# A change to a kernel

A Trainium2 kernel in Tile. Each change is traced through the code before it is run; then its result is given, and at the end why.

## The inputs

The reference program's inputs, by name, type and shape:

~~~text
x: float32 [8, 100, 1024]
ctx_2048: float32 [8, 722, 1024]
L0_attn_Wq: float32 [1024, 1024]
L0_attn_Wk: float32 [1024, 1024]
L0_attn_Wv: float32 [1024, 2048]
L0_attn_Wg: float32 [1024, 2048]
L0_attn_Wo: float32 [2048, 1024]
L0_attn_g_norm_weight: float32 [256]
L0_xattn_wq: float32 [1024, 2048]
L0_xattn_wk: float32 [1024, 512]
L0_xattn_wv: float32 [1024, 512]
L0_xattn_wo: float32 [2048, 1024]
L0_xattn_wk_ctx: float32 [1024, 512]
L0_xattn_wv_ctx: float32 [1024, 512]
L0_xattn_q_norm_w: float32 [128]
L0_xattn_k_norm_w: float32 [128]
L0_ffn_w_gate: float32 [4096, 1024]
L0_ffn_w_up: float32 [4096, 1024]
L0_ffn_w_down: float32 [1024, 4096]
~~~

## The kernel

This version passes the check below.

~~~python
import math
import concourse.bass as bass
import concourse.tile as tile
from concourse import bass_isa, mybir
from concourse.masks import make_identity
from concourse._compat import with_exitstack
F32 = mybir.dt.float32
FR = mybir.dt.float32r
AF = mybir.ActivationFunctionType
ALU = mybir.AluOpType
PSUM = bass.MemoryType.PSUM
DRAM = bass.MemoryType.DRAM
RED = bass_isa.ReduceOp
P = 128
B, T, D = 8, 100, 1024
NB = 4
N = NB * T
KT = D // P
QT = KT // 2
SC, SH = 722, 362
SN = [SH, SC - SH]
NC = 7
ORDER = (6, 5, 0, 1, 2, 3, 4)
C5 = SC - 5 * P
R6 = SC + T - 6 * P
T6 = T - R6
N6 = 4 * R6
NH1 = 8
NKV = 4
NHID = 32
UNITS = NHID // 2
NEG = -1.0e30
LN_EXP = "natural_log_exp_and_others"
@with_exitstack
def decoder_layer(ctx, tc, xT, cT, w1, wo1, w2, wo2, wc, w3, wd, gw, qw, kw, trig, dec, mask, out):
    nc = tc.nc
    def sbuf(name, bufs, side=None):
        return tc.tile_pool(name=name, bufs=bufs, side=side, reuse_waits="tile")
    cp = ctx.enter_context(sbuf("const", 1))
    wp = ctx.enter_context(sbuf("wp", 1))
    dr = ctx.enter_context(tc.tile_pool(name="dr", bufs=1, space=DRAM))
    ps = ctx.enter_context(tc.tile_pool(name="ps", bufs=1, space=PSUM))
    banks = {"a": 3, "s": 4, "v": 1}
    def bank(tag):
        return ps.tile([P, 512], F32, tag=tag, name=tag, bufs=banks[tag])
    def f32(ap):
        return ap.bitcast(F32)
    def bt(ap):
        return ap.rearrange("p (b t) -> p b t", b=NB)
    def split(dst, src):
        split2(dst[:, 0], dst[:, 1], src)
    def split2(hi, lo, src):
        nc.scalar.copy(hi, src)
        nc.vector.tensor_tensor(lo, src, f32(hi), ALU.subtract)
    def load_w(src, w=None, parts=1):
        st = wp.tile([P, KT * P], F32, tag="wst", name="wst", bufs=3)
        if w is None:
            w = wp.tile([P, 2, KT * P], FR, tag="w", name="w", bufs=4)
        for i in range(parts):
            c = slice(i * KT * P // parts, (i + 1) * KT * P // parts)
            nc.sync.dma_start(out=st[:, c], in_=src[:, c])
            split(w[:, :, c], st[:, c])
        return w
    def load_ws(i):
        w = wp.tile([P, 2, KT * P], FR, tag="w", name="w", bufs=4)
        nc.sync.dma_start(out=f32(w), in_=f32(wcd[i]))
        return w
    def mm3(acc, lh, ll, rh, rl, start, stop, chain=False):
        nc.tensor.matmul(acc, lh, rh, start=start, stop=False, skip_group_check=chain)
        nc.tensor.matmul(acc, lh, rl, start=False, stop=False, skip_group_check=chain)
        nc.tensor.matmul(acc, ll, rh, start=False, stop=stop, skip_group_check=chain)
    def mmw(acc, w, k, rh, rl, start, stop):
        c = slice(k * P, (k + 1) * P)
        mm3(acc, w[:, 0, c], w[:, 1, c], rh, rl, start, stop)
    turn = [0]
    def acc_tag():
        turn[0] += 1
        return "as"[turn[0] % 2]
    def proj(w, z, n=N, tag="a"):
        acc = bank(tag)[:, :n]
        for k in range(KT):
            t = z[k // QT]
            mmw(acc, w, k, t[:, 0, k % QT, :n], t[:, 1, k % QT, :n], k == 0, k == KT - 1)
        return acc
    def ln_exp():
        tc.keep_in_program_order(nc.scalar.preload_act_table_set(LN_EXP))
    def inv_root(pool, ss, eps, n=N, pin=False):
        r = pool.tile([P, n], F32, tag="r0", name="r0")
        ln = nc.scalar.activation(r, ss, AF.Ln, bias=eps)
        if pin:
            tc.keep_in_program_order(ln)
        nc.scalar.activation(r, r, AF.Exp, scale=-0.5)
        q = pool.tile([P, n], F32, tag="r1", name="r1")
        nc.scalar.activation(q, r, AF.Square)
        nc.vector.scalar_tensor_tensor(q, ss, eps, q, ALU.add, ALU.mult)
        nc.vector.scalar_tensor_tensor(q, q, 3.0, r, ALU.subtract, ALU.mult)
        return q
    def all_red(pool, x, tag, op=RED.add):
        y = pool.tile([P, N], F32, tag=tag, name=tag)
        nc.gpsimd.partition_all_reduce(y, x, P, op)
        return y
    def rope(pool, acc, cosw, sinw, tag="t1", op=ALU.add):
        t1 = pool.tile([P, N], F32, tag=tag, name=tag)
        t2 = pool.tile([P, N], F32, tag="t2", name="t2")
        h = P // 2
        nc.scalar.copy(t2[0:h], acc[h:P])
        nc.scalar.copy(t2[h:P], acc[0:h])
        nc.vector.tensor_tensor(bt(t1), bt(acc), cosw[:, None, :].to_broadcast([P, NB, T]), ALU.mult)
        nc.vector.tensor_tensor(bt(t2), bt(t2), sinw[:, None, :].to_broadcast([P, NB, T]), ALU.mult)
        nc.vector.tensor_tensor(t1, t1, t2, op)
        return t1
    def tokens_first(pool, acc, copied=True):
        vt = acc
        if copied:
            vt = pool.tile([P, N], F32, tag="vt", name="vt", bufs=1)
            nc.scalar.copy(vt, acc)
        tr = bank("s")
        for b in range(NB):
            nc.tensor.transpose(tr[0:T, b * P:(b + 1) * P], vt[:, b * T:(b + 1) * T], ident)
        return tr[0:T]
    o1d = dr.tile([NH1, P, 2, 2, 2, N], FR, name="o1d")
    qd = dr.tile([NKV, 4, P, B, 2, T], FR, name="qd")
    kd = dr.tile([NKV, P, B, 2, T], FR, name="kd")
    vd = dr.tile([NKV, T, B, 2, P], FR, name="vd")
    o2d = dr.tile([B, P, NKV, 4, 2, T], FR, name="o2d")
    zd = dr.tile([2, P, KT, N], F32, name="zd")
    zd2 = dr.tile([2, P, KT, N], F32, name="zd2")
    wcd = dr.tile([2 * NKV, P, 2, KT * P], FR, name="wcd")
    hd = dr.tile([QT - 1, 7, P, 2, QT, N], FR, name="hd")
    h3d = dr.tile([4, P, 2, QT, N], FR, name="h3d")
    bp = ctx.enter_context(sbuf("big", 2 * KT // QT))
    def big(shape):
        return bp.tile(shape, FR, tag="big", name="big")
    ident = cp.tile([P, P], F32, name="ident")
    make_identity(nc, ident)
    onem = cp.tile([P, P], F32, name="onem")
    nc.vector.memset(onem, 1.0 / D)
    onem7 = cp.tile([P, P], F32, name="onem7")
    nc.vector.memset(onem7, 1.0 / (D - P))
    def const(v, name):
        t = cp.tile([P, 1], F32, name=name)
        nc.vector.memset(t, v)
        return t
    eps_ln = const(1e-5, "eps_ln")
    eps_o = const(256e-5, "eps_o")
    eps_k = const(128e-6, "eps_k")
    rks = []
    for i in range(2):
        rk = cp.tile([P, 6], F32, name=f"rk{i}")
        nc.vector.memset(rk, 1.0)
        rks.append(rk)
    msk = cp.tile([P, 2, T], F32, name="msk")
    wts = cp.tile([P, 4], F32, name="wts")
    gws = cp.tile([P, 2], F32, name="gws")
    kws = cp.tile([P, 1], F32, name="kws")
    tq = cp.tile([P, 2, T], F32, name="tq")
    tk = cp.tile([P, 2, T], F32, name="tk")
    def load_constants(p, trg):
        dcy = p.tile([T, NH1, T], F32, name="dcy", bufs=1)
        nc.sync.dma_start(out=dcy, in_=dec)
        nc.sync.dma_start(out=msk, in_=mask)
        nc.sync.dma_start(out=wts[:, 0:2], in_=gw)
        nc.sync.dma_start(out=wts[:, 2:3], in_=qw)
        nc.sync.dma_start(out=wts[:, 3:4], in_=kw)
        nc.vector.tensor_scalar(gws, wts[:, 0:2], -8.0, None, ALU.mult)
        nc.vector.tensor_scalar(kws, wts[:, 3:4], -0.5 * math.sqrt(P), None, ALU.mult)
        nc.vector.tensor_scalar(tq, trg[:, 2:4], wts[:, 2:3], None, ALU.mult)
        nc.vector.tensor_scalar(tk, trg[:, 2:4], wts[:, 3:4], None, ALU.mult)
        for t in (tq, tk):
            sw = p.tile([P, T], F32, tag="vt", name="sw", bufs=1)
            nc.vector.tensor_copy(sw, t[:, 1])
            nc.vector.tensor_copy(t[0:P // 2, 1], sw[P // 2:P])
            nc.vector.tensor_copy(t[P // 2:P, 1], sw[0:P // 2])
        return dcy
    def out_proj(half, w, load_o, res, yp, ybufs, p, make_z, dst, after=None):
        og = load_o(half)
        y = yp.tile([P, KT, N], F32, tag="y", name="y", bufs=ybufs)
        s1 = p.tile([P, N], F32, tag="s1", name="s1", bufs=2)
        first = 4 if half == 0 else 1
        for ms in [range(first)] + [[m] for m in range(first, KT)]:
            if half == 1 and KT - 1 in ms:
                early = norm_early(y, s1, p)
            accs = [bank(("aaasaaaa", "sssaaass")[half][m])[:, :N] for m in ms]
            for c in range(2):
                for m, acc in zip(ms, accs):
                    wt = load_w(w[m, c])
                    for k in range(KT):
                        kt = c * KT + k
                        rh, rl = og(kt)
                        a = acc if len(rh.shape) == 2 else bt(acc)
                        mmw(a, wt, k, rh, rl, kt == 0, kt == 2 * KT - 1)
            for m, acc in zip(ms, accs):
                rs = yp.tile([P, N], F32, tag="rs", name="rs", bufs=2)
                nc.sync.dma_start(out=rs, in_=res[half, :, m])
                if half == 1 and m == KT - 1:
                    nc.vector.tensor_tensor(rs, rs, early[0], ALU.subtract)
                nc.vector.tensor_tensor(y[:, m], acc, rs, ALU.add)
                if half == 0 or m < KT - 1:
                    add_up(s1, y, m)
        z = make_z(half)
        if half == 0:
            scaled(y, norm_root(y, s1, p), lambda m: dst[half, :, m], z)
        else:
            norm_more(y, early, p, KT - 1)
            norm_late(y, early, p, lambda m: dst[half, :, m], z)
        if after is not None:
            after(half, y)
        return z
    def add_up(s1, y, m):
        if m > 0:
            nc.vector.tensor_tensor(s1, y[:, 0] if m == 1 else s1, y[:, m], ALU.add)
    def squares(y, p, ms):
        s2 = None
        for m in ms:
            sq = p.tile([P, y.shape[2]], F32, tag="sq", name="sq", bufs=2)
            nc.scalar.activation(sq, y[:, m], AF.Square)
            if s2 is None:
                s2 = sq
            else:
                s3 = p.tile([P, y.shape[2]], F32, tag="s2", name="s2", bufs=2)
                nc.vector.tensor_tensor(s3, s2, sq, ALU.add)
                s2 = s3
        return s2
    def scaled(y, r, dst, z=None):
        for m in range(KT):
            nc.vector.scalar_tensor_tensor(y[:, m], y[:, m], -0.5, r, ALU.mult, ALU.mult)
            if z is not None:
                split(z[m // QT][:, :, m % QT], y[:, m])
            nc.sync.dma_start(out=dst(m), in_=y[:, m])
    def norm_root(y, s1, p):
        n = y.shape[2]
        mean = bank("s")[:, :n]
        nc.tensor.matmul(mean, onem, s1, start=True, stop=True)
        for m in range(KT):
            nc.vector.tensor_tensor(y[:, m], y[:, m], mean, ALU.subtract)
        var = bank("v")[:, :n]
        nc.tensor.matmul(var, onem, squares(y, p, range(KT)), start=True, stop=True)
        vs = p.tile([P, n], F32, tag="vs", name="vs")
        nc.scalar.copy(vs, var)
        return inv_root(p, vs, eps_ln, n)
    def norm_early(y, s1, p, first=KT - 1):
        n = y.shape[2]
        mean = bank("s")[:, :n]
        nc.tensor.matmul(mean, onem7, s1, start=True, stop=True)
        f = (KT - 1) / first
        for m in range(first):
            nc.vector.scalar_tensor_tensor(y[:, m], mean, -f, y[:, m], ALU.mult, ALU.add)
        var, delta = bank("v")[:, :n], bank("s")[:, :n]
        nc.tensor.matmul(var, onem, squares(y, p, range(first)), start=True, stop=False, skip_group_check=True)
        return mean, var, f, delta, first
    def norm_more(y, early, p, m):
        _, var, _, delta, first = early
        nc.tensor.matmul(delta, onem, y[:, m], start=m == first, stop=m == KT - 1, skip_group_check=True)
        nc.tensor.matmul(var, onem, squares(y, p, [m]), start=False, stop=m == KT - 1, skip_group_check=True)
    def norm_late(y, early, p, dst, z=None):
        _, var, _, delta, _ = early
        n = y.shape[2]
        vs = p.tile([P, n], F32, tag="vs", name="vs")
        nc.scalar.activation(vs, delta, AF.Square)
        nc.vector.tensor_tensor(vs, var, vs, ALU.subtract)
        r = inv_root(p, vs, eps_ln, n)
        for m in range(KT):
            nc.vector.tensor_tensor(y[:, m], y[:, m], delta, ALU.subtract)
        scaled(y, r, dst, z)
    H = QT * P
    def load_raw(src):
        st = wp.tile([P, KT * P], F32, tag="wst", name="wst", bufs=3)
        if isinstance(src, list):
            for i, s in enumerate(src):
                nc.sync.dma_start(out=st[:, i * H:(i + 1) * H].rearrange("p (u c) -> p u c", u=QT), in_=s)
        else:
            nc.sync.dma_start(out=st, in_=src)
        return st
    def w_split(src, w=None):
        if w is None:
            w = wp.tile([P, 2, KT * P], FR, tag="w", name="w", bufs=4)
        split(w, src)
        return w
    def seven(pool, src0, src1, zb, tags, temp=None, got=None, into=None):
        r0, r1 = load_raw(src0), load_raw(src1)
        a11, a12, a21, a22 = r0[:, :H], r0[:, H:], r1[:, :H], r1[:, H:]
        x, y, z = (bank(t)[:, :N] for t in tags)
        def prod(acc, wt, b, start=True, stop=True):
            t, c = wt
            for k in range(QT):
                e = slice(c * H + k * P, c * H + (k + 1) * P)
                mm3(acc, t[:, 0, e], t[:, 1, e], zb[b][:, 0, k], zb[b][:, 1, k],
                    start and k == 0, stop and k == QT - 1, True)
        def first(acc, name):
            with tc.high_priority():
                if into is not None:
                    nc.vector.tensor_tensor(into[name], acc, into[name], ALU.add)
                    return None
                t = temp()
                nc.scalar.copy(t, acc)
            return t
        def rest(t, acc, name):
            with tc.high_priority():
                t = t if into is None else into[name]
                nc.vector.tensor_tensor(t, acc, t, ALU.add)
            if got is not None:
                got(name, t)
        ta = w_split(r0)
        v = pool.tile([P, 2 * H], F32, tag="ws", name="ws", bufs=1)
        nc.vector.tensor_tensor(v[:, :H], a21, a22, ALU.add)
        nc.vector.tensor_tensor(a21, a11, a21, ALU.subtract)
        nc.vector.tensor_tensor(a11, v[:, :H], a11, ALU.subtract)
        nc.vector.tensor_tensor(v[:, H:], a12, a11, ALU.subtract)
        yield
        prod(x, (ta, 0), "b11")
        p1 = first(x, "c11")
        td = pool.tile([P, 2, H], FR, tag="wd", name="wd", bufs=1)
        split(td, a11)
        yield
        prod(z, (ta, 1), "b21")
        rest(p1, z, "c11")
        tb = w_split(r1)
        yield
        prod(x, (td, 0), "t2", start=False)
        u2 = first(x, "c21")
        yield
        prod(y, (tb, 0), "t3")
        p7 = first(y, "c22")
        tv = w_split(v)
        yield
        prod(x, (tv, 0), "t1", start=False)
        rest(p7, x, "c22")
        yield
        prod(y, (tb, 1), "t4", start=False)
        rest(u2, y, "c21")
        yield
        prod(x, (tv, 1), "b22", start=False)
        if into is not None:
            rest(None, x, "c12")
        else:
            got("c12", x)
    def in_turn(units):
        at = sorted((7 * i + 2 * j, i) for i in range(len(units)) for j in range(-1, 7))
        started = {}
        for _, i in at:
            make, then = units[i]
            if i not in started:
                started[i] = make()
            try:
                next(started[i])
            except StopIteration:
                then()
    with sbuf("l1", 2) as p:
        def temp():
            return p.tile([P, N], F32, tag="tp", name="tp", bufs=10)
        zb = {}
        for half in range(2):
            for j in (1, 2):
                zb["b%d%d" % (j, half + 1)] = big([P, 2, QT, N])
            if half == 0:
                w0 = load_w(w1[0, 0], parts=4)
            for k in range(KT):
                xs = temp()
                nc.sync.dma_start(out=xs, in_=xT[half, :, k])
                split(zb["b%d%d" % (k // QT + 1, half + 1)][:, :, k % QT], xs)
            if half == 0:
                wk0 = load_w(w1[0, 1])
                trg = p.tile([P, 4, T], F32, name="trg", bufs=1)
                nc.sync.dma_start(out=trg, in_=trig)
        x = [[zb["b11"], zb["b21"]], [zb["b12"], zb["b22"]]]
        dcy = load_constants(p, trg)
        def mixed(k):
            if k == 0:
                for name in ("t1", "t2", "t3"):
                    zb[name] = p.tile([P, 2, QT, N], FR, tag="zt", name=name, bufs=3)
            r = {}
            for name, half, kk in (("b11", 0, k), ("b12", 1, k), ("b21", 0, QT + k), ("b22", 1, QT + k)):
                r[name] = temp()
                nc.sync.dma_start(out=r[name], in_=xT[half, :, kk])
            r["t3"] = temp()
            for name, dst, a, b in (("t3", "t3", "b22", "b12"), ("t1", "b12", "b12", "b11"),
                                    ("t2", "b22", "b22", "b12"), ("t4", "b21", "b21", "b22")):
                nc.vector.tensor_tensor(r[dst], r[a], r[b], ALU.subtract)
                if name == "t4":
                    r4.append(r[dst])
                else:
                    split(zb[name][:, :, k], r[dst])
        r4 = []
        HB = ((0, 0), (1, 1), (0, 1), (1, 0))
        qk, v, oo, ss = {}, {}, {}, {}
        def of_qk(half, i, acc):
            qk[half, i] = rope(p, acc, trg[:, 2 * i], trg[:, 2 * i + 1], f"qk{i}", ALU.subtract)
        def of_v(half, blk, acc, copied):
            tr = tokens_first(p, acc, copied)
            v[half, blk] = p.tile([T, NB * P], F32, tag=f"v{blk}", name="vv")
            nc.scalar.copy(v[half, blk], tr)
        def core(h):
            for half in range(2):
                q, k = qk[half, 0], qk[half, 1]
                pf = p.tile([T, NB, T], F32, tag="pf", name="pf")
                s = bt(bank("v")[0:T, :N])
                for b in range(NB):
                    e = slice(b * T, (b + 1) * T)
                    nc.tensor.matmul(s[:, b], k[:, e], q[:, e], start=True, stop=True)
                nc.vector.tensor_tensor(pf, s, dcy[:, h, None, :].to_broadcast([T, NB, T]), ALU.mult)
                ot = p.tile([P, 2, N], F32, tag="ot", name="ot")
                sq = p.tile([P, 2, N], F32, tag="sq", name="sq", bufs=1)
                for blk in range(2):
                    vv = v[half, blk]
                    o = bank("s")[:, :N]
                    for b in range(NB):
                        nc.tensor.matmul(bt(o)[:, b], vv[:, b * P:(b + 1) * P], pf[:, b], start=True, stop=True)
                    nc.scalar.activation(ot[:, blk], o, AF.Copy, scale=gws[:, blk:blk + 1])
                    nc.scalar.activation(sq[:, blk], o, AF.Square)
                nc.vector.tensor_tensor(sq[:, 0], sq[:, 0], sq[:, 1], ALU.add)
                oo[half], ss[half] = ot, all_red(p, sq[:, 0], "ss")
            w = wp.tile([P, 2, KT * P], FR, tag="w", name="w", bufs=4)
            st = load_raw(wc[h])
            nc.scalar.copy(w[:, 0], st)
            nc.scalar.activation(w[:, 1], f32(w[:, 0]), AF.Copy, scale=-1.0)
            nc.sync.dma_start(out=f32(wcd[h]), in_=f32(w))
            nc.gpsimd.dma_start(out=f32(wcd[h])[:, 1], in_=st, accum_op=ALU.add)
        def gated(h, g):
            ln_exp()
            rs = [inv_root(p, ss[half], eps_o, pin=True) for half in range(2)]
            for half, r in enumerate(rs):
                t = oo[half]
                nc.vector.tensor_tensor(t, t, r[:, None, :].to_broadcast([P, 2, N]), ALU.mult)
                for blk in range(2):
                    nc.vector.tensor_tensor(t[:, blk], t[:, blk], g[half, blk], ALU.mult)
                of = p.tile([P, 2, N], FR, tag="of", name="of", bufs=1)
                split2(of, t, t)
                nc.sync.dma_start(out=f32(o1d[h, :, half, :, 0]), in_=f32(of))
                nc.sync.dma_start(out=f32(o1d[h, :, half, :, 1]), in_=t)
        def silu(acc, t=None):
            t = temp() if t is None else t
            nc.scalar.activation(t, acc, AF.Silu)
            return t
        for i in range(2):
            for half in range(2):
                of_qk(half, i, proj((w0, wk0)[i], x[half]))
            mixed(i)
        for blk in range(2):
            w = load_w(w1[0, 2 + blk])
            for half in range(2):
                of_v(half, blk, proj(w, x[half]), True)
            mixed(2 + blk)
        core(0)
        wg = [load_w(w1[0, 4 + blk]) for blk in range(2)]
        gated(0, {(half, blk): silu(proj(wg[blk], x[half])) for half in range(2) for blk in range(2)})
        zb["t4"] = big([P, 2, QT, N])
        for k in range(QT):
            split(zb["t4"][:, :, k], r4[k])
        C = ("c11", "c22", "c21", "c12")
        def unit(h, i, then):
            c = {}
            return (lambda: seven(p, w1[h, i], w1[h, i + 1], zb, "ass", temp, c.__setitem__),
                    lambda: then(h, [(hb, c[name]) for hb, name in zip(HB, C)]))
        def after_qk(h, c):
            for (half, i), acc in c:
                of_qk(half, i, acc)
        def after_v(h, c):
            for (half, blk), acc in c:
                of_v(half, blk, acc, (half, blk) == HB[3])
            core(h)
        def after_g(h, c):
            gated(h, {hb: silu(acc, None if hb == HB[3] else acc) for hb, acc in c})
        in_turn([unit(h, i, then) for h in range(1, NH1) for i, then in ((0, after_qk), (2, after_v), (4, after_g))])
    def load_o1(half):
        t = [big([P, 2, 2, 2, N]) for _ in range(4)]
        for h in range(NH1):
            nc.sync.dma_start(out=f32(t[h // 2][:, h % 2]), in_=f32(o1d[h, :, half]))
        return lambda k: (t[k // 4][:, k // 2 % 2, k % 2, 0], t[k // 4][:, k // 2 % 2, k % 2, 1])
    z1pool = sbuf("z1", 4)
    z1p = z1pool.__enter__()
    with sbuf("ln1", 1) as p:
        z1 = [out_proj(half, wo1, load_o1, xT, p, 2, p, lambda _: [z1p.tile([P, 2, QT, N], FR, tag="z", name="z")
                                                                 for _ in range(2)], zd) for half in range(2)]
    kapool = sbuf("ka", 2, "right")
    ka = kapool.__enter__()
    cz = []
    def load_context(b):
        cz.clear()
        for hf in range(2):
            n = SN[hf]
            z = [big([P, 2, QT, SH]) for _ in range(2)]
            for k in range(0, KT, 2):
                cs = wp.tile([P, KT * P], F32, tag="wst", name="cs", bufs=3)
                cs = cs[:, :2 * n].rearrange("p (k n) -> p k n", k=2)
                nc.sync.dma_start(out=cs, in_=cT[b, :, k:k + 2, hf * SH:hf * SH + n])
                split(z[k // QT][:, :, k % QT:k % QT + 2, :n], cs)
            cz.append(z)
    def context_keys(kv):
        kall = ka.tile([P, 2, SC + T], FR, tag="kall", name="kall")
        wk = load_ws(2 * kv)
        sq = ka.tile([P, SC], F32, tag="ksq", name="ksq", bufs=1)
        ss = ka.tile([P, 6 * P], F32, tag="kss", name="kss", bufs=1)
        row = dr.tile([6, P], F32, tag="row", name="row", bufs=2)
        nc.gpsimd.memset(ss[:, SC:], 1.0)
        def step(hf):
            n, at = SN[hf], slice(hf * SH, hf * SH + SN[hf])
            acc = proj(wk, cz[hf], n)
            nc.scalar.activation(sq[:, at], acc, AF.Square)
            nc.gpsimd.partition_all_reduce(ss[:, at], sq[:, at], P, RED.add)
            nc.scalar.activation(kall[:, 0, at], acc, AF.Copy, scale=kws)
            nc.vector.scalar_tensor_tensor(kall[:, 1, at], acc, kws, f32(kall[:, 0, at]), ALU.mult, ALU.subtract)
            if hf:
                nc.sync.dma_start(out=row.rearrange("c p -> (c p)")[None, :], in_=ss[0:1])
        return step, (kall, row)
    def context_values(kv):
        wv = load_ws(2 * kv + 1)
        vt = ka.tile([P, SC], F32, bufs=1, tag="cvt", name="cvt")
        for hf in range(2):
            copy = nc.scalar.copy if hf == 0 else nc.vector.tensor_copy
            copy(vt[:, hf * SH:hf * SH + SN[hf]], proj(wv, cz[hf], SN[hf]))
        return vt
    early = []
    with sbuf("l2", 2) as p:
        for kv in range(NKV):
            for i0, i1 in ((0, 4), (4, 6)) if kv == 0 else ((0, 2), (2, 4), (4, 6)):
                if (kv, i0) == (0, 4):
                    load_context(0)
                ws = [load_w(w2[kv, i]) for i in range(i0, i1)]
                if (kv, i0) in ((1, 2), (2, 2)):
                    step, kept = context_keys(kv - 1)
                    early.append(kept)
                if (kv, i0) in ((1, 2), (2, 0), (2, 2), (3, 0)):
                    step(i0 == 0)
                for half in range(2):
                    bs = slice(half * NB, (half + 1) * NB)
                    for i in range(i0, i1):
                        acc = proj(ws[i - i0], z1[half], tag=acc_tag())
                        if i == 5:
                            tr = tokens_first(p, acc).rearrange("p (b d) -> p b d", b=NB)
                            vs = p.tile([T, NB, 2, P], FR, tag="vs", name="vs", bufs=1)
                            split2(vs[:, :, 0], vs[:, :, 1], tr)
                            nc.sync.dma_start(out=f32(vd[kv, :, bs]), in_=f32(vs))
                            continue
                        sq = p.tile([P, N], F32, tag="sq", name="sq")
                        nc.scalar.activation(sq, acc, AF.Square)
                        ss = all_red(p, sq, "ss")
                        tb = tq if i < 4 else tk
                        t = rope(p, acc, tb[:, 0], tb[:, 1])
                        r = inv_root(p, ss, eps_k)
                        nc.vector.scalar_tensor_tensor(
                            t, t, -0.5 if i < 4 else -0.5 * math.sqrt(P), r, ALU.mult, ALU.mult)
                        d = p.tile([P, NB, 2, T], FR, tag="d", name="d", bufs=3)
                        split2(d[:, :, 0], d[:, :, 1], bt(t))
                        nc.sync.dma_start(out=f32(qd[kv, i, :, bs] if i < 4 else kd[kv, :, bs]), in_=f32(d))
    z1pool.__exit__(None, None, None)
    y2pool = sbuf("y2", 1)
    y2p = y2pool.__enter__()
    with sbuf("cx", 2) as p, sbuf("c1", 1) as p1:
        ph = p1.tile([P, NC, N], FR, name="ph")
        pl = p1.tile([P, NC, N], FR, name="pl")
        valls = [p1.tile([P, NC, 2, P], FR, name=f"vall{i}") for i in range(2)]
        for t in [ph[:, 0], pl[:, 0]] + [v[:, 6] for v in valls]:
            nc.gpsimd.memset(f32(t), 0.0)
        for b in range(B):
            if b > 0:
                load_context(b)
            for kv in range(NKV):
                if early:
                    kall, row = early.pop(0)
                else:
                    step, (kall, row) = context_keys(kv)
                    step(0)
                    step(1)
                nc.sync.dma_start(out=f32(kall[:, :, SC:]), in_=f32(kd[kv, :, b]))
                vall = valls[kv % 2]
                nc.sync.dma_start(out=f32(vall[C5:P, 5]), in_=f32(vd[kv, 0:P - C5, b]))
                nc.sync.dma_start(out=f32(vall[0:R6, 6]), in_=f32(vd[kv, P - C5:T, b]))
                q = p.tile([P, 4, 2, T], FR, tag="q", name="q")
                nc.sync.dma_start(out=f32(q).rearrange("p h l t -> p h (l t)"),
                                  in_=f32(qd[kv, :, :, b]).rearrange("h p l t -> p h (l t)"))
                vt = context_values(kv)
                for c0, c1, rows in ((0, 3, P), (3, 5, P), (5, 6, C5)):
                    tr = bank("s")
                    for c in range(c0, c1):
                        nc.tensor.transpose(tr[0:rows, (c - c0) * P:(c - c0 + 1) * P], vt[:, c * P:c * P + rows], ident)
                    src = tr[0:rows, 0:(c1 - c0) * P].rearrange("p (c d) -> p c d", d=P)
                    split2(vall[0:rows, c0:c1, 0], vall[0:rows, c0:c1, 1], src)
                rr = p.tile([P, 6], F32, tag="rr", name="rr")
                with nc.allow_non_contiguous_dma("a row turned into a column"):
                    nc.sync.dma_start(out=rr, in_=row.rearrange("c p -> p c"))
                r0 = p.tile([P, 6], F32, tag="rr0", name="rr0")
                nc.scalar.activation(r0, rr, AF.Ln, bias=eps_k)
                nc.scalar.activation(r0, r0, AF.Exp, scale=-0.5)
                r1 = p.tile([P, 6], F32, tag="rr1", name="rr1")
                nc.vector.tensor_tensor(r1, r0, r0, ALU.mult)
                nc.vector.scalar_tensor_tensor(r1, rr, eps_k, r1, ALU.add, ALU.mult)
                rk = rks[kv % 2]
                nc.vector.scalar_tensor_tensor(rk[:, 0:5], r1[:, 0:5], 3.0, r0[:, 0:5], ALU.subtract, ALU.mult)
                nc.vector.scalar_tensor_tensor(rk[0:C5, 5:6], r1[0:C5, 5:6], 3.0, r0[0:C5, 5:6], ALU.subtract, ALU.mult)
                s = p1.tile([P, NC, N], F32, tag="s", name="s")
                mx = p.tile([P, N], F32, tag="mx", name="mx")
                def part(ap, c):
                    ap = bt(ap)
                    return ap[0:R6, :, T6:] if c == 6 else ap
                for j, c in enumerate(ORDER):
                    rows, n, t0 = (R6, N6, T6) if c == 6 else (P, N, 0)
                    sp = bank("s")[0:rows, :n]
                    kh, kl = (kall[:, i, c * P:c * P + rows] for i in range(2))
                    mm3(bt(sp), kh, kl, q[:, :, 0, t0:], q[:, :, 1, t0:], True, True)
                    sc = s[0:rows, j, :n]
                    if c >= 5:
                        nc.vector.scalar_tensor_tensor(
                            bt(sc), bt(sp), rk[:, 5:6] if c == 5 else 1.0,
                            msk[0:rows, c - 5, None, t0:].to_broadcast([rows, 4, T - t0]), ALU.mult, ALU.add)
                    else:
                        nc.scalar.activation(sc, sp, AF.Copy, scale=rk[:, c:c + 1])
                        nc.vector.tensor_tensor(mx, s[:, 1] if j == 2 else mx, sc, ALU.max)
                    if j == 2:
                        m6 = part(mx, 6)
                        nc.vector.tensor_tensor(m6, m6, bt(s[0:R6, 0, :N6]), ALU.max)
                mb = all_red(p, mx, "mb", RED.max)
                sm = p.tile([P, N], F32, tag="mx", name="sm")
                for j0, j1 in ((0, 1), (1, 3), (3, 5), (5, 7)):
                    if j0 == 0:
                        e = s[0:R6, 0, :N6]
                        nc.vector.tensor_tensor(bt(e), bt(e), part(mb, 6), ALU.subtract)
                        hl = ph[0:R6, 0, :N6], pl[0:R6, 0, :N6]
                    else:
                        e = s[:, j0:j1]
                        nc.vector.tensor_tensor(e, e, mb[:, None, :].to_broadcast([P, j1 - j0, N]), ALU.subtract)
                        hl = ph[:, j0:j1], pl[:, j0:j1]
                    nc.scalar.activation(e, e, AF.Exp)
                    split2(*hl, e)
                    for j in range(max(j0, 2), j1):
                        nc.vector.tensor_tensor(sm, s[:, 1] if j == 2 else sm, s[:, j], ALU.add)
                    if j0 == 1:
                        s6 = part(sm, 6)
                        nc.vector.tensor_tensor(s6, s6, bt(s[0:R6, 0, :N6]), ALU.add)
                sb = all_red(p, sm, "mb")
                ov = bank("v")[:, :N]
                for j in (1, 0, 2, 3, 4, 5, 6):
                    c = ORDER[j]
                    n = N6 if c == 6 else N
                    o = bt(ov)[:, :, T6:] if c == 6 else bt(ov)
                    mm3(o, vall[:, c, 0], vall[:, c, 1], bt(ph[:, j, :n]), bt(pl[:, j, :n]),
                        j == 1, j == NC - 1)
                r = p.tile([P, N], F32, bufs=1, tag="r0", name="r0")
                nc.scalar.activation(r, sb, AF.Ln)
                nc.scalar.activation(r, r, AF.Exp, scale=-1.0)
                nc.vector.tensor_tensor(sb, sb, r, ALU.mult)
                nc.vector.scalar_tensor_tensor(r, sb, 2.0, r, ALU.subtract, ALU.mult)
                of = p.tile([P, N], F32, bufs=1, tag="ofs", name="ofs")
                nc.vector.scalar_tensor_tensor(of, ov, -1.0, r, ALU.mult, ALU.mult)
                oh = p.tile([P, 4, 2, T], FR, bufs=1, tag="oh", name="oh")
                split2(oh[:, :, 0], oh[:, :, 1], bt(of))
                nc.sync.dma_start(out=f32(o2d[b, :, kv]), in_=f32(oh))
    def load_o2(half):
        t = [big([P, NB, 4, 2, T]) for _ in range(NKV)]
        for g in range(NKV):
            nc.sync.dma_start(
                out=f32(t[g]).rearrange("p b h l t -> p b (h l t)"),
                in_=f32(o2d[half * NB:(half + 1) * NB, :, g]).rearrange("b p h l t -> p b (h l t)"))
        return lambda k: (t[k // 4][:, :, k % 4, 0], t[k // 4][:, :, k % 4, 1])
    kapool.__exit__(None, None, None)
    fp = ctx.enter_context(sbuf("fp", 1, "right"))
    z2p = ctx.enter_context(sbuf("z2", 1, "right"))
    zb = {}
    def z_tile():
        return z2p.tile([P, 2, QT, N], FR, tag="z", name="z", bufs=3)
    def f_tile():
        return fp.tile([P, 2, QT, N], FR, tag="f", name="f")
    b12 = f_tile()
    def make_z2(half):
        return [b12 if half == 1 else z_tile(), z_tile()]
    def after2(half, y):
        if half == 0:
            return
        for name in ("t1", "t2", "t3", "t4"):
            zb[name] = big([P, 2, QT, N])
        def put(name, j, a, b):
            t = y2p.tile([P, N], F32, tag="mix", name="mix", bufs=3)
            nc.vector.tensor_tensor(t, a, b, ALU.subtract)
            split(zb[name][:, :, j], t)
            return t
        for j in range(QT):
            r = []
            for k in (j, QT + j):
                r.append(y2p.tile([P, N], F32, tag="rs", name="rs", bufs=2))
                nc.sync.dma_start(out=r[-1], in_=zd2[0, :, k])
            t2 = put("t2", j, y[:, QT + j], put("t1", j, y[:, j], r[0]))
            put("t3", j, y[:, QT + j], y[:, j])
            put("t4", j, r[1], t2)
    with sbuf("lnp2", 1) as p:
        z2 = [out_proj(half, wo2, load_o2, zd, y2p, 1, p, make_z2, zd2, after2) for half in range(2)]
    zb["b11"], zb["b21"], zb["b22"] = z2[0][0], z2[0][1], z2[1][1]
    sppool = sbuf("sp", 1, "right")
    sp = sppool.__enter__()
    def temp():
        return sp.tile([P, N], F32, tag="s", name="s", bufs=10)
    C = ("c11", "c12", "c21", "c22")
    ws = [[load_w(w3[i, part]) for part in range(2)] for i in range(2)]
    gs = {}
    for half in range(2):
        for i in range(2):
            ag, au = (proj(w, z2[half], tag=acc_tag()) for w in ws[i])
            t = temp()
            nc.scalar.activation(t, ag, AF.Silu)
            nc.vector.tensor_tensor(t, t, au, ALU.mult)
            gs[C[2 * i + half]] = t
    y2pool.__exit__(None, None, None)
    ffpool = sbuf("ff", 1)
    ff = ffpool.__enter__()
    ORDER7 = ("b11", "b21", "b22", "t1", "t3", "t2", "t4")
    gates, hid = {}, {}
    def gated_block(u, name, acc):
        if u not in hid:
            hid[u] = ff.tile([P, 4, N], F32, tag="r", name="r")
        r = hid[u]
        at = r[:, C.index(name)]
        if acc is None:
            nc.vector.tensor_copy(at, gs[name])
        else:
            nc.vector.tensor_tensor(at, acc, gates[u, name], ALU.mult)
        done[u] = done.get(u, 0) + 1
        if done[u] == 4:
            combine(u, r)
    done = {}
    def combine(u, r):
        h = ff.tile([P, 7, N], FR, tag="h", name="h")
        q, j = u // QT, u % QT
        if q == QT - 1:
            split2(h[:, 0:4], r, r)
            nc.sync.dma_start(out=f32(h3d[:, :, 0, j]).rearrange("c p n -> p c n"), in_=f32(h[:, 0:4]))
            nc.sync.dma_start(out=f32(h3d[:, :, 1, j]).rearrange("c p n -> p c n"), in_=r)
            return
        t = ff.tile([P, 4, N], F32, tag="t", name="t")
        pairs = r.rearrange("p (i x) n -> p i x n", x=2)
        nc.vector.tensor_tensor(t[:, 0:2], pairs[:, :, 1], r[:, 0:2], ALU.subtract)
        nc.vector.tensor_tensor(t[:, 2], r[:, 3], t[:, 0], ALU.subtract)
        nc.vector.tensor_tensor(t[:, 3], r[:, 2], t[:, 2], ALU.subtract)
        split2(h[:, 3:7], t, t)
        split2(h[:, 1:3], r[:, 2:4], r[:, 2:4])
        split2(h[:, 0], r[:, 0], r[:, 0])
        to = lambda a, b, l: f32(hd[q, a:b, :, l, j]).rearrange("c p n -> p c n")
        nc.sync.dma_start(out=to(0, 7, 0), in_=f32(h))
        nc.sync.dma_start(out=to(0, 1, 1), in_=r[:, 0:1])
        nc.sync.dma_start(out=to(1, 3, 1), in_=r[:, 2:4])
        nc.sync.dma_start(out=to(3, 7, 1), in_=t)
    def gate_unit(u):
        def got(name, acc):
            t = temp() if name == "c12" else acc
            nc.scalar.activation(t, acc, AF.Silu)
            gates[u, name] = t
        return lambda: seven(fp, w3[2 * u, 0], w3[2 * u + 1, 0], zb, "ass", temp, got), lambda: None
    def up_unit(u):
        return (lambda: seven(fp, w3[2 * u, 1], w3[2 * u + 1, 1], zb, "ass", temp,
                              lambda name, acc: gated_block(u, name, acc)), lambda: after_up(u))
    pools = []
    def after_up(u):
        if u == QT:
            load_chunk(0, down_order[:1])
        elif u == UNITS - 2:
            load_y(fp)
        elif u == UNITS - 1:
            ffpool.__exit__(None, None, None)
            sppool.__exit__(None, None, None)
            load_y(ctx.enter_context(sbuf("yy", 1)))
            pools.append(sbuf("hk", 1))
            hk = pools[0].__enter__()
            hk_slots.append(lambda: hk.tile([P, 2, QT, N], FR, tag="h", name="h", bufs=2))
            slots[0:0] = hk_slots * 2
    slots = [f_tile, z_tile, z_tile] + [lambda: big([P, 2, QT, N])] * 4 + [z_tile]
    down_order = ("b11", "b21", "t2", "t3", "t1", "t4", "b22")
    chunk, hk_slots = {}, []
    y2 = []
    def next_slot():
        slots.append(slots.pop(0))
        return slots[-1]()
    def load_chunk(q, names):
        for name in names:
            chunk[q, name] = next_slot()
            nc.sync.dma_start(out=f32(chunk[q, name]), in_=f32(hd[q, ORDER7.index(name)]))
    def load_y(pool):
        for _ in range(2):
            m = 2 * len(y2)
            y2.append(pool.tile([P, 2, 2 * N], F32, tag="y", name="y", bufs=2))
            for half in range(2):
                nc.sync.dma_start(out=y2[-1][:, :, half * N:(half + 1) * N], in_=zd2[half, :, m:m + 2])
    class rows:
        shape = (P, KT, N)
        def __init__(self, half):
            self.at = slice(half * N, (half + 1) * N)
        def __getitem__(self, key):
            return y2[key[1] // 2][:, key[1] % 2, self.at]
    def down_w(q, m):
        w = wd[q * QT:(q + 1) * QT, m // QT].rearrange("u p c -> p u c")
        c = m % QT * 2 * P
        return [w[:, :, c + i * P:c + (i + 1) * P] for i in range(2)]
    def down_unit(q, m):
        def make():
            if m == 0 and q == 0:
                load_chunk(0, down_order[1:])
            z = {name: chunk[q, name] for name in ORDER7}
            into = {"c%d%d" % (i + 1, j + 1): y2[m // 2][:, i, j * N:(j + 1) * N] for i in range(2) for j in range(2)}
            return seven(fp, down_w(q, m), down_w(q, m + 1), z, "ass", into=into)
        def then():
            if m != 2:
                return
            if q < QT - 2:
                load_chunk(q + 1, down_order)
            else:
                for half in range(2):
                    z3.append([next_slot() for _ in range(2)])
                    for i in range(2):
                        nc.sync.dma_start(out=f32(z3[half][i]), in_=f32(h3d[2 * i + half]))
        return make, then
    for name in C:
        gated_block(0, name, None)
    z3 = []
    in_turn([unit(u) for u in range(1, UNITS) for unit in (gate_unit, up_unit)]
            + [down_unit(q, m) for q in range(QT - 1) for m in range(0, KT, 2)])
    pools[0].__exit__(None, None, None)
    slots = [slot for slot in slots if slot not in hk_slots]
    ln_exp()
    with sbuf("ln3", 2, "right") as lnp:
        ws = []
        for half in range(2):
            y = rows(half)
            s1 = lnp.tile([P, N], F32, tag="s1", name="s1", bufs=2)
            early = None
            for m in range(KT):
                if half == 0:
                    w = None
                    if m >= QT:
                        w = next_slot().rearrange("p l k n -> p l (k n)")[:, :, :KT * P]
                    ws.append(w_split(load_raw(down_w(QT - 1, m)), w))
                elif m == KT - 2:
                    early = norm_early(y, s1, lnp, m)
                acc = proj(ws[m], z3[half], tag=acc_tag())
                if early:
                    nc.vector.scalar_tensor_tensor(y[:, m], early[0], -early[2], y[:, m], ALU.mult, ALU.add)
                nc.vector.tensor_tensor(y[:, m], y[:, m], acc, ALU.add)
                if early:
                    norm_more(y, early, lnp, m)
                else:
                    add_up(s1, y, m)
            dst = lambda m, half=half: out[:, m, half * N:(half + 1) * N]
            if half == 0:
                scaled(y, norm_root(y, s1, lnp), dst)
            else:
                norm_late(y, early, lnp, dst)
def _chunks(w, n):
    import numpy as np
    K, M = w.shape
    a = w.reshape(K // (n * P), n, P, M // P, P)
    return np.ascontiguousarray(a.transpose(3, 0, 2, 1, 4)).reshape(M // P, K // (n * P), P, n * P)
def _constants():
    import numpy as np
    inv = 1.0 / 10000.0 ** (np.arange(0, P, 2, dtype=np.float32) / np.float32(P))
    fr = np.arange(T, dtype=np.float32)[:, None] * inv.astype(np.float32)[None, :]
    cos, sin = np.cos(fr).T, np.sin(fr).T
    c = np.concatenate([cos, cos], 0)
    s = np.concatenate([sin, -sin], 0)
    sc = np.float32(P ** -0.5)
    trig = np.stack([c * sc, s * sc, c, s], 1).astype(np.float32)
    gamma = 1.0 - np.exp2(-5.0 - np.arange(NH1, dtype=np.float64))
    i = np.arange(T)
    diff = i[None, :] - i[:, None]
    d = np.where(diff[None] >= 0, np.exp2(np.log2(gamma)[:, None, None] * np.maximum(diff, 0)[None]), 0.0)
    dec = np.ascontiguousarray(d.transpose(1, 0, 2)).astype(np.float32)
    own = np.where(diff < 0, np.float32(NEG), np.float32(0.0)).astype(np.float32)
    mask = np.zeros((P, 2, T), np.float32)
    mask[C5:, 0] = own[:P - C5]
    mask[:R6, 1] = own[P - C5:]
    return trig, dec, mask
def kernel(**inputs):
    import numpy as np
    import concourse.bacc as bacc
    from concourse.bass_utils import run_bass_kernel_spmd as run
    a = {k: np.asarray(v) for k, v in inputs.items()}
    xT = a["x"].reshape(2, N, KT, P).transpose(0, 3, 2, 1)
    cT = a["ctx_2048"].reshape(B, SC, KT, P).transpose(0, 3, 2, 1)
    q, k, v, g = (_chunks(a["L0_attn_W" + c], KT)[:, 0] for c in "qkvg")
    w1 = np.concatenate([q[:, None], k[:, None], v.reshape(NH1, 2, P, -1), g.reshape(NH1, 2, P, -1)], 1)
    wo1 = _chunks(a["L0_attn_Wo"], KT)
    q, k, v = (_chunks(a["L0_xattn_w" + c], KT)[:, 0] for c in "qkv")
    w2 = np.concatenate([q.reshape(NKV, 4, P, -1), k[:, None], v[:, None]], 1)
    wo2 = _chunks(a["L0_xattn_wo"], KT)
    k, v = (_chunks(a["L0_xattn_w%s_ctx" % c], KT)[:, 0] for c in "kv")
    wc = np.stack([k, v], 1).reshape(2 * NKV, P, -1)
    g, u = (_chunks(a["L0_ffn_w_" + c].T, KT)[:, 0] for c in ("gate", "up"))
    w3 = np.stack([g, u], 1)
    wd = _chunks(a["L0_ffn_w_down"].T, 2).reshape(2, QT, UNITS, P, 2 * P).transpose(2, 0, 3, 1, 4)
    wd = wd.reshape(UNITS, 2, P, KT * P)
    gw = a["L0_attn_g_norm_weight"].reshape(2, P).T
    qw = a["L0_xattn_q_norm_w"].reshape(P, 1)
    kw = a["L0_xattn_k_norm_w"].reshape(P, 1)
    trig, dec, mask = _constants()
    ins = dict(xT=xT, cT=cT, w1=w1, wo1=wo1, w2=w2, wo2=wo2, wc=wc, w3=w3, wd=wd, gw=gw, qw=qw, kw=kw,
               trig=trig, dec=dec, mask=mask)
    nc = bacc.Bacc("TRN2", target_bir_lowering=False, num_devices=1)
    arrays, args = {}, []
    for name, arr in ins.items():
        arr = np.ascontiguousarray(arr)
        arrays["in_" + name] = arr
        args.append(nc.dram_tensor("in_" + name, arr.shape, mybir.dt.from_np(arr.dtype), kind="ExternalInput").ap())
    args.append(nc.dram_tensor("out_y", (P, KT, 2 * N), F32, kind="ExternalOutput").ap())
    with tile.TileContext(nc, schedule_with_timeline_sim=True) as tc:
        decoder_layer(tc, *args)
    r = run(nc, [arrays], core_ids=[0])
    y = np.asarray(r.results[0]["out_y"])
    return np.ascontiguousarray(y.reshape(P, KT, B, T).transpose(2, 3, 1, 0)).reshape(B, T, D)
~~~

## The check

Each version is built for the chip and then run in the instruction-level simulator with its race detector on. The run must end, and the outputs must be finite and agree with the reference within bounds. A version can fail by a data race, a semaphore race, a deadlock, NaN or inf, wrong values, a read of memory that it has not written, or a refusal by the build. The simulator fills memory that was never written with NaN and refuses most reads of bytes that still belong to an earlier tile. Tile gives a tile its slot at its first write; tiles of one tag take their slots in the order in which the code first writes them, while other ready work may be reordered; a deadlock over slots is found when the kernel is built. The race detector takes semaphore waits and drains, with what follows from them, as order. Queue order serves between TensorE's matmuls and transposes, except in the row-tile case below; on another engine it does not order a compute instruction's write after an earlier compute instruction's read, whatever the distance. It also counts as data races, when nothing orders them, two engines on one PSUM bank and 32-partition quadrant, reads included; two matmuls from different row tiles of one tiling mode into one bank and quadrant; and two Pool instructions in which different Q7 cores both read or both write the same 16 partitions, the cores being counted from each operand's start partition. A wait on an engine's compute instruction covers its earlier compute instructions. Most reads of SBUF or PSUM bytes last written under another tensor's name are refused, padding included.

## Change 1, to the kernel above

~~~diff
--- before.py
+++ after.py
@@ -118,7 +118,8 @@
         for b in range(NB):
             nc.tensor.transpose(tr[0:T, b * P:(b + 1) * P], vt[:, b * T:(b + 1) * T], ident)
         return tr[0:T]
-    o1d = dr.tile([NH1, P, 2, 2, 2, N], FR, name="o1d")
+    o1d = dr.tile([QT, P, 2, 2, 2, N], FR, name="o1d")
+    o1m = dr.tile([7, P, QT, N], F32, name="o1m")
     qd = dr.tile([NKV, 4, P, B, 2, T], FR, name="qd")
     kd = dr.tile([NKV, P, B, 2, T], FR, name="kd")
     vd = dr.tile([NKV, T, B, 2, P], FR, name="vd")
@@ -423,10 +424,25 @@
                 nc.vector.tensor_tensor(t, t, r[:, None, :].to_broadcast([P, 2, N]), ALU.mult)
                 for blk in range(2):
                     nc.vector.tensor_tensor(t[:, blk], t[:, blk], g[half, blk], ALU.mult)
+                if h >= QT:
+                    continue
                 of = p.tile([P, 2, N], FR, tag="of", name="of", bufs=1)
                 split2(of, t, t)
                 nc.sync.dma_start(out=f32(o1d[h, :, half, :, 0]), in_=f32(of))
                 nc.sync.dma_start(out=f32(o1d[h, :, half, :, 1]), in_=t)
+            if h < QT:
+                return
+            b1, b2 = oo[0], oo[1]
+            t1, t2, t4, t3 = g[0, 0], g[1, 1], g[0, 1], b2[:, 0]
+            nc.vector.tensor_tensor(t1, b2[:, 0], b1[:, 0], ALU.subtract)
+            nc.vector.tensor_tensor(t3, b2[:, 1], b2[:, 0], ALU.subtract)
+            nc.vector.tensor_tensor(t2, b2[:, 1], t1, ALU.subtract)
+            nc.vector.tensor_tensor(t4, b1[:, 1], t2, ALU.subtract)
+            to = lambda a, n: o1m[a:a + n, :, h - QT].rearrange("c p n -> p c n")
+            nc.sync.dma_start(out=to(0, 2), in_=b1)
+            nc.sync.dma_start(out=to(2, 2), in_=b2)
+            for i, t in enumerate((t1, t2, t4)):
+                nc.sync.dma_start(out=o1m[4 + i, :, h - QT], in_=t)
         def silu(acc, t=None):
             t = temp() if t is None else t
             nc.scalar.activation(t, acc, AF.Silu)
@@ -461,16 +477,81 @@
         def after_g(h, c):
             gated(h, {hb: silu(acc, None if hb == HB[3] else acc) for hb, acc in c})
         in_turn([unit(h, i, then) for h in range(1, NH1) for i, then in ((0, after_qk), (2, after_v), (4, after_g))])
-    def load_o1(half):
-        t = [big([P, 2, 2, 2, N]) for _ in range(4)]
-        for h in range(NH1):
-            nc.sync.dma_start(out=f32(t[h // 2][:, h % 2]), in_=f32(o1d[h, :, half]))
-        return lambda k: (t[k // 4][:, k // 2 % 2, k % 2, 0], t[k // 4][:, k // 2 % 2, k % 2, 1])
     z1pool = sbuf("z1", 4)
     z1p = z1pool.__enter__()
+    def z1_tile():
+        return z1p.tile([P, 2, QT, N], FR, tag="z", name="z")
+    class halfrows:
+        def __init__(self, tiles, half):
+            self.tiles, self.at, self.shape = tiles, slice(half * N, (half + 1) * N), (P, KT, N)
+        def __getitem__(self, key):
+            return self.tiles[key[1] // 2][:, key[1] % 2, self.at]
+    def by_eight(y, w, og, half, s1, p, load=None):
+        early = None
+        for m in range(KT):
+            if half == 1 and m == KT - 1:
+                early = norm_early(y, s1, p)
+            wt = load_w(w(m))
+            if load is not None:
+                load(m)
+            acc = bank(acc_tag())[:, :N]
+            for k in range(KT):
+                rh, rl = og(k)
+                a = acc if len(rh.shape) == 2 else bt(acc)
+                mmw(a, wt, k, rh, rl, k == 0, k == KT - 1)
+            if early:
+                nc.vector.scalar_tensor_tensor(y[:, m], early[0], -early[2], y[:, m], ALU.mult, ALU.add)
+            nc.vector.tensor_tensor(y[:, m], y[:, m], acc, ALU.add)
+            if half == 1 and not early:
+                add_up(s1, y, m)
+            yield early
     with sbuf("ln1", 1) as p:
-        z1 = [out_proj(half, wo1, load_o1, xT, p, 2, p, lambda _: [z1p.tile([P, 2, QT, N], FR, tag="z", name="z")
-                                                                 for _ in range(2)], zd) for half in range(2)]
+        yt = [p.tile([P, 2, 2 * N], F32, name=f"y{i}") for i in range(QT)]
+        ys = [halfrows(yt, half) for half in range(2)]
+        s1 = [p.tile([P, N], F32, tag="s1", name="s1", bufs=2) for _ in range(2)]
+        def load_o1(half):
+            t = [big([P, 2, 2, 2, N]) for _ in range(2)]
+            for h in range(QT):
+                nc.sync.dma_start(out=f32(t[h // 2][:, h % 2]), in_=f32(o1d[h, :, half]))
+            return lambda k: (t[k // 4][:, k // 2 % 2, k % 2, 0], t[k // 4][:, k // 2 % 2, k % 2, 1])
+        def load_rows(half, m):
+            if m % 2 == 0:
+                nc.sync.dma_start(out=yt[m // 2][:, :, half * N:(half + 1) * N], in_=xT[half, :, m:m + 2])
+        OPS = ("b11", "b21", "t3", "b22", "t1", "t2", "t4")
+        with sbuf("op1", 1) as op:
+            zb = {}
+            tiles = {"b11": lambda: op.tile([P, 2, QT, N], FR, name="ob"), "b22": lambda: big([P, 2, QT, N]),
+                     "t4": lambda: big([P, 2, QT, N])}
+            og = load_o1(0)
+            eight = by_eight(ys[0], lambda m: wo1[m, 0], og, 0, s1[0], p,
+                             lambda m: load_rows(0, m))
+            next(eight)
+            for name in ("b11", "b21", "t2", "t3", "t1", "t4", "b22"):
+                z = zb[name] = tiles.get(name, z1_tile)()
+                nc.sync.dma_start(out=f32(z[:, 1]), in_=o1m[OPS.index(name)])
+                next(eight)
+                split2(z[:, 0], z[:, 1], f32(z[:, 1]))
+            for m in range(KT):
+                load_rows(1, m)
+            og = load_o1(1)
+            def rows_unit(m):
+                def w(mm):
+                    v = wo1[mm, 1].rearrange("p (h b c) -> p b h c", b=2, c=P)
+                    return [v[:, i] for i in range(2)]
+                into = {"c%d%d" % (i + 1, j + 1): yt[m // 2][:, i, j * N:(j + 1) * N]
+                        for i in range(2) for j in range(2)}
+                def then():
+                    for i in (m, m + 1):
+                        add_up(s1[0], ys[0], i)
+                return lambda: seven(op, w(m), w(m + 1), zb, "ass", into=into), then
+            in_turn([rows_unit(m) for m in range(0, KT, 2)])
+        z1 = [[z1_tile() for _ in range(2)]]
+        scaled(ys[0], norm_root(ys[0], s1[0], p), lambda m: zd[0, :, m], z1[0])
+        for early in by_eight(ys[1], lambda m: wo1[m, 0], og, 1, s1[1], p):
+            pass
+        z1.append([z1_tile() for _ in range(2)])
+        norm_more(ys[1], early, p, KT - 1)
+        norm_late(ys[1], early, p, lambda m: zd[1, :, m], z1[1])
     kapool = sbuf("ka", 2, "right")
     ka = kapool.__enter__()
     cz = []
~~~

### Trace

1. Hunks in order.
   - `o1d` shrinks to 4 heads. A new DRAM tile `o1m` [7,128,4,400] F32 appears.
   - `gated` keeps the `o1d` path for h < 4. For h >= 4 it forms t1..t4 in place in `g` and `oo` tiles and stores seven operands into `o1m`.
   - The module-level `load_o1` goes. `z1_tile`, `halfrows` and `by_eight` (tags "wst", "w", banks "a"/"s") come in.
   - The `ln1` block is rewritten: four tiles y0..y3 [128,2,800], two `s1`, a nested pool `op`, `seven` on heads 4..7, then the two norms.

2. `o1d`: the writer runs for h = 0..3 and the reader for `h in range(QT)`. The reader fills `t[h // 2][:, h % 2]`, which is [128,2,2,400], from `o1d[h, :, half]` of the same shape. `k // 4`, `k // 2 % 2`, `k % 2` for k = 0, 5, 7 give (head 0, blk 0), (head 2, blk 1), (head 3, blk 1). `wo1[m, 0]` holds contraction blocks 0..7, which are heads 0..3 with two blocks each. Indices agree.

3. Are the mixed operands those that `seven` wants? In `mixed`, t3 = b22-b12, t1 = b12-b11, t2 = b22-t1, t4 = b21-t2. Here b1 = `oo[0]` holds b11 and b21, and b2 = `oo[1]` holds b12 and b22.
   - t1 = b2[:,0]-b1[:,0] is taken first, while b12 is still there.
   - t3 = b2[:,1]-b2[:,0] then overwrites b12, which nothing reads afterwards.
   - t2 = b2[:,1]-t1 and t4 = b1[:,1]-t2 follow.
   The four match.

4. Where do t1, t2, t4 live? `g[0, 0]`, `g[1, 1]`, `g[0, 1]` are c11, c22, c21, given by `silu(acc, ...)` on "tp" tiles in place. Only HB[3] = (1,0) comes from PSUM, and its silu goes to a new temp. So none of the three is PSUM, and a DMA from them is legal. Their last gate multiply precedes the overwrite in code, so Tile orders it.

5. Can the longer lives exhaust "tp" (10 slots) or "ot" (2)? A gate unit of h >= 4 holds 4 temps, three of them until its stores land. The next unit's first products start at 7(i+1), five ticks before the end at 7i+12, and need at most two or three more: 7 of 10. For their data the stores wait only on vector work that precedes them. "ot" is rewritten by `core(h+1)`, after `gated(h)` in code. No cycle.

6. `o1m` coverage: `to(0, 2)` writes planes 0,1; `to(2, 2)` writes 2,3 after t3 replaced b12; the loop writes 4,5,6. h-QT runs 0..3 on all 128 partitions and 400 columns, so every byte is written. `OPS` = b11, b21, t3, b22, t1, t2, t4 is the plane order. Both sides of `to` are [128,2,400].

7. Loading the operands: the DMA puts raw data in `f32(z[:, 1])`, [128,4,400] on both sides. Then `split2` copies it to z[:,0] as FR and computes z[:,1] = z[:,1] - z[:,0] elementwise in place, output FR. The scalar copy reads z[:,1] before the vector write, a tracked hazard. Both halves are written before any matmul.

8. Slots.
   - The loop order b11, b21, t2, t3, t1, t4, b22 gives one "ob", four "z" (b21, t2, t3, t1), and two "big".
   - `load_o1(0)` took two "big", making four of four.
   - `load_o1(1)` reuses those two after the 8 groups of `eight`. One first `next` and seven in the loop give m = 0..7, all emitted before `load_o1(1)`.
   - `z1[0]` and `z1[1]` take "z" slots whose last readers are the units of `in_turn`, emitted earlier.
   Every wait points backwards.

9. SBUF space is near the limit, so in bytes.
   - Common to old and new: const about 4192, wp 3·4096+4·8192 = 45056, big 51200.
   - New: z1 51200; ln1 = y 4·6400 + s1 3200 + sq 3200 + s2 3200 + vs, r0, r1 4800 = 40000; op = ob 12800 + ws 4096 + wd 4096 = 20992. Sum 112192.
   - The `l1` pool: tp 16000, trg 1600, dcy 3200, zt 38400, qk 6400, t2 3200, vt 1600, v0/v1 8192, pf 3200, ot 6400, sq 3200, ss 3200, r0/r1 6400, of 3200, ws 4096, wd 4096. Sum 112384.
   Totals are 212640 new and 212832 for the `l1` phase, against about 208 KiB, the usable size the Trainium skill gives. The new phase fits with about 200 bytes left.

10. Weights for `seven`: `wo1[mm, 1]` is 1024 columns, (h b c) with h = 4, b = 2, c = 128. `v[:, i]` is [128,4,128] for blk i, and `load_raw` puts it at `i * H`. So a11 multiplies blk 0 of four heads, matching b11[k] for head 4+k. a12 pairs with b21.

11. `into`: c(i+1)(j+1) is row m+i, half j, as in `down_unit`. Is each initialised? Half 0: `load_rows(0, m)` at even m loads both rows before the add in `by_eight`. Half 1: `load_rows(1, m)` for all m precedes `in_turn`. High-priority adds in `seven` still carry the data dependency. Each c receives all its terms through `first` and `rest`.

12. Sums. `then` runs at the eighth `next` of a unit (7 yields), when c11 and c21 are done, and adds rows m, m+1 to `s1[0]`. Unit 0 starts with y0+y1, and the last adds rows 6, 7. For half 1, `by_eight` adds rows 0..6 to `s1[1]`, then `norm_early` takes the mean with `onem7`, f = 1. Row 7 becomes y - mean + acc. `norm_more` has m == first == 7, so `delta` starts and stops there and `var` stops there. Same formula as `out_proj`.

13. PSUM: at half 1, m = 7, mean, the accumulator and delta need at most three of four "s" banks; "v" holds var after `norm_root` has released it. The accumulator tag alternates; 16 added calls leave the parity unchanged. `seven` takes "a","s","s" per unit, two units overlapping: two "a" of three, four "s" of four. No other "s" user is emitted inside `in_turn`, since `then` does only vector adds. Every group's readers precede its bank's reuse.

14. Name capture: `zb` is rebound, but the `l1` closures that read it have all run. `early` from the `for` is used by `norm_late` before `early = []`. `og` is passed by argument, so the later rebind does not reach `eight`. `halfrows.shape[2]` is 400 for `squares`. `z1` keeps its [half][2] form, and `zd` gets both halves from `scaled`.

15. Values: the added cost is one more seven-product level with hi/lo splits, whose rounding is of the same kind as in the q, k, v and FFN parts. Small fp32 cancellation only; the bound itself is not printed.

16. Weighing: no uncovered read, wrong index or cyclic wait was found. The riskiest new piece is the nested `op` pool; its 112192 bytes stay under `l1`'s 112384. The in-place t3 is closed by t1 being taken before it. The forecast is a pass, the remaining doubt being slot scheduling.

Verdict before the run: it passes the check (chance of passing: 86 in 100).

### Result

The version passed the check. It also gave the right result on a Trainium2 chip.

## Why change 1 passed

A near version read memory that it had not written, or went out of bounds:

~~~text
RuntimeError: Attempt to read data for sbuf tensor y0_4316 (id: 528) accessed memory that's potentially conflicting with
  - t2_280 (line 371, id: 53)
~~~

From that version to this one:

~~~diff
--- before.py
+++ after.py
@@ -487,5 +487,5 @@
         def __getitem__(self, key):
             return self.tiles[key[1] // 2][:, key[1] % 2, self.at]
-    def by_eight(y, w, og, half, s1, p):
+    def by_eight(y, w, og, half, s1, p, load=None):
         early = None
         for m in range(KT):
@@ -493,4 +493,6 @@
                 early = norm_early(y, s1, p)
             wt = load_w(w(m))
+            if load is not None:
+                load(m)
             acc = bank(acc_tag())[:, :N]
             for k in range(KT):
@@ -513,7 +515,7 @@
                 nc.sync.dma_start(out=f32(t[h // 2][:, h % 2]), in_=f32(o1d[h, :, half]))
             return lambda k: (t[k // 4][:, k // 2 % 2, k % 2, 0], t[k // 4][:, k // 2 % 2, k % 2, 1])
-        def load_rows(half):
-            for i in range(QT):
-                nc.sync.dma_start(out=yt[i][:, :, half * N:(half + 1) * N], in_=xT[half, :, 2 * i:2 * i + 2])
+        def load_rows(half, m):
+            if m % 2 == 0:
+                nc.sync.dma_start(out=yt[m // 2][:, :, half * N:(half + 1) * N], in_=xT[half, :, m:m + 2])
         OPS = ("b11", "b21", "t3", "b22", "t1", "t2", "t4")
         with sbuf("op1", 1) as op:
@@ -522,7 +524,7 @@
                      "t4": lambda: big([P, 2, QT, N])}
             og = load_o1(0)
-            eight = by_eight(ys[0], lambda m: wo1[m, 0], og, 0, s1[0], p)
+            eight = by_eight(ys[0], lambda m: wo1[m, 0], og, 0, s1[0], p,
+                             lambda m: load_rows(0, m))
             next(eight)
-            load_rows(0)
             for name in ("b11", "b21", "t2", "t3", "t1", "t4", "b22"):
                 z = zb[name] = tiles.get(name, z1_tile)()
@@ -530,5 +532,6 @@
                 next(eight)
                 split2(z[:, 0], z[:, 1], f32(z[:, 1]))
-            load_rows(1)
+            for m in range(KT):
+                load_rows(1, m)
             og = load_o1(1)
             def rows_unit(m):
~~~

The easiest place to break is the first trip of `by_eight` for half 0. It ends in `nc.vector.tensor_tensor(y[:, m], y[:, m], acc, ALU.add)`, which reads the residual rows in `y0`. Tile takes dependencies from code order, so a load emitted after that add cannot feed it.

Here `load(m)` stands before the add. At m = 0, 2, 4, 6 it stores rows m and m+1 of half 0 into `yt[m // 2]`, so both rows are written before the trips that add to them. Half 1 is filled by `load_rows(1, m)` before `in_turn`, whose `into` adds touch it first.

The near version ran `next(eight)` and only then `load_rows(0)`. A generator runs up to its `yield`, so trip m = 0 had already read `y0`. Those bytes still carried an earlier tile's name, and the message says so: a read of `y0_4316` conflicts with `t2_280`. The message does not name the instruction; the m = 0 add is likely, as the only read of `y0` emitted before the load. The deciding rule is the checker's: most reads of SBUF or PSUM bytes last written under another tensor's name are refused.

The trace in hindsight. The forecast was right. Step 11 decided it: "`load_rows(0, m)` at even m loads both rows before the add in `by_eight`", exactly the order the near version lacked. Step 16 ranked the `op` pool as riskiest instead; the run also settles that space fits, and step 9's sums recount to 212640 and 212832 against about 208 KiB. Step 1 is false in "The module-level `load_o1` goes": that function is defined inside `decoder_layer`. Step 16 is false in giving the `op` pool 112192 bytes: by step 9 that is the sum of `z1`, `ln1` and `op`, and `op` alone takes 20992. Step 15 had no printed bound to test against; the pass settles it for the check's data, and the chip run also gave the right result. The slot doubt left in step 16 is settled too.

To carry over. When an accumulation moves into a generator that is stepped by hand, check that the load of the accumulated rows is emitted before the first `next`, or inside the body ahead of the add, since the body up to `yield` runs at that call.
